# A change to a kernel

A Trainium2 kernel in raw Bass. Each change is traced through the code before it is run; then its result is given, and at the end why.

## The inputs

From the reference program:

~~~python
kernel_name = 'mk_gnn_preln_d4_gnn_r32_9aa2c1'
~~~

The reference program's inputs, by name, type and shape:

~~~text
x: float32 [3125, 256]
src: int32 [50000]
dst: int32 [50000]
edge_attr_5: float32 [50000, 5]
edge_weight: float32 [50000]
L0_gnn_edge_rep: float32 [6250, 256]
L0_gnn_W1: float32 [512, 256]
L0_gnn_g1: float32 [256]
L0_gnn_b1: float32 [256]
L0_gnn_W2a: float32 [256, 512]
L0_gnn_g2a: float32 [512]
L0_gnn_b2a: float32 [512]
L0_gnn_W2b: float32 [512, 256]
L0_gnn_g2b: float32 [256]
L0_gnn_b2b: float32 [256]
L0_gnn_epsilon: float32 []
L1_gnn_lin0_w: float32 [256, 256]
L1_gnn_lin0_b: float32 [256]
L1_gnn_conv_w: float32 [3, 256, 256]
L2_gnn_weight: float32 [256, 256]
L2_gnn_attn_l: float32 [4, 64]
L2_gnn_attn_r: float32 [4, 64]
L3_gnn_W1: float32 [256, 256]
L3_gnn_b1: float32 [256]
L3_gnn_W2: float32 [256, 256]
L3_gnn_b2: float32 [256]
L3_gnn_wa1: float32 [256]
L3_gnn_ba1: float32 [1]
L3_gnn_wa2: float32 [256]
L3_gnn_ba2: float32 [1]
~~~

## The kernel

This version passes the check below. Parts that the changes do not touch are left out, as marked.

~~~python
from contextlib import ExitStack
import concourse.bass as bass
from concourse import mybir
# ... lines 4 to 9 stand in the diff
N = 3125
E = 50000
H = 256
NT = -(-N // P)
NP = NT * P
LAST = N - (NT - 1) * P
BLK = 448
NB = -(-N // BLK)
LD = NB * BLK
JH = H // P
# ... lines 20 to 23 left out
PER = -(-E // P)
# ... lines 25 to 28 left out
SPARE = NP * LD
MROWS = NP + P
COPIES = 3
HEADS = 4
OC = H // HEADS
XW = H + 2 * HEADS
GROUPS = ((0, 4), (4, 3))
RING = 3
RINGW = 4 * BLK
ALPHA = 0.9
VECS = (("g2a", 4), ("b2a", 4), ("g2b", 2), ("b2b", 2), ("lin0_b", 2), ("ab1", 2), ("wa1", 2))
V0 = {name: sum(n for _, n in VECS[:k]) for k, (name, _) in enumerate(VECS)}
LOADS = 6 + len(VECS) + 3
WP2 = 4
WTAIL = (CH - NHALF * WP2) // (2 * HALF)
assert WTAIL * 2 * HALF + NHALF * WP2 == CH
# ... lines 45 to 50 stand in the diff
    return chain_per(j % COPIES) * i + j // COPIES
def chain_total(c):
    return chain_per(c) * ITER
class Signal:
    def __init__(self, sem):
        self.sem, self.n, self.extra = sem, 0, 0
    def on(self, ins, by=1):
        ins.then_inc(self.sem, by)
        self.n += by
        return self.n + self.extra
def wait(eng, sem, value):
    if isinstance(value, int) and value <= 0:
        return
    eng.wait_ge(sem, value)
def loop(eng, count, body, signals=()):
# ... lines 66 to 68 left out
    with eng.Fori(1, count) as i:
# ... lines 70 to 72 left out
    for s in signals:
        assert s.n == start[s] + 2 * per[s]
        s.extra = 0
        s.n = start[s] + per[s] * count
def psum_plan():
    tg = [(j, g) for j in range(JH) for g in range(-(-NT // 4))]
    pairs = [(g,) for g in range(-(-NT // 2))]
    dense = [(b0, j, b) for b0, nb in GROUPS for j in range(JH) for b in range(b0, b0 + nb)]
# ... lines 81 to 96 left out
    for li in range(3):
# ... lines 98 to 108 left out
def gnn_kernel(nc, x, src, dst, edge_weight, edge_rep, W1, g1, b1, W2a, g2a, b2a, W2b, g2b, b2b,
# ... lines 110 to 112 left out
    number = {(s, k): g for g, (s, k, _) in enumerate(plan)}
    nth, seen = [], {"A": 0, "V": 0}
    for _, _, who in plan:
        seen[who] += 1
        nth.append(seen[who])
    with ExitStack() as ctx:
        def sb(name, shape, dt=F32):
            return ctx.enter_context(nc.sbuf_tensor(name, shape, dt))
        def sem(name):
            return ctx.enter_context(nc.semaphore(name))
# ... lines 123 to 125 left out
        tab_p = nc.dram_tensor("tab_p", (NP, H), F32).ap()
        tab_q = nc.dram_tensor("tab_q", (NP, H), F32).ap()
        zbuf = nc.dram_tensor("zbuf", (P, CH, H), F32).ap()
        msum = [nc.dram_tensor(f"msum{c}", (MROWS, H), F32).ap() for c in range(COPIES)]
        tab_x = nc.dram_tensor("tab_x", (NP, XW), F32).ap()
        tab_l = nc.dram_tensor("tab_l", (NP, HEADS), F32).ap()
# ... lines 132 to 138 stand in the diff
                n *= d
            v = reg[:, at:at + n]
            if len(dims) == 1:
                return v
            if len(dims) == 2:
                return v.rearrange("p (a b) -> p a b", a=dims[0])
            return v.rearrange("p (a b c) -> p a b c", a=dims[0], b=dims[1])
        RA, RB, RC, RD, RE, RF = (k * W_ for k in range(6))
# ... lines 147 to 153 stand in the diff
        gq = view(at, 2 * HALF, H); at += 2 * HALF * H
        zz = view(at, 2 * HALF, 2 * H); at += 4 * HALF * H
        table = view(at, TC, FIELDS); at += TC * FIELDS
        midx = view(at, TC).bitcast(I32); at += TC
        g1row = view(at, H); at += H
        b1row = view(at, H); at += H
        arow = view(at, H); at += H
        brow = view(at, H); at += H
        assert at <= 6 * W_
        zin = view(RD, 2 * HALF, H)
        mo = view(RD + 2 * HALF * H, 2 * HALF, H)
        p_nat, er_nat, erT = view(RD, NT, H), view(RE, NT, H), view(RF, JH, NP)
        mean_row = view(RE + TC, H)
        tmp_i = view(RE, TC).bitcast(I32)
        zeros = ring_t[:, 0:LD]
        raw_src = ring_t[:, LD:LD + PER].bitcast(I32)
        raw_dst = ring_t[:, LD + PER:LD + 2 * PER].bitcast(I32)
        raw_w = ring_t[:, LD + 2 * PER:LD + 3 * PER]
        at = LD + 3 * PER
        eqm = [ring_t[:, at + k * P:at + (k + 1) * P] for k in range(HALF)]
        eqd = [ring_t[:, at + k * P:at + (k + 1) * P] for k in range(2)]; at += 2 * P
        eqp = [ring_t[:, at + k * P:at + (k + 1) * P] for k in range(2)]; at += 2 * P
        low = [ring_t[:, at + k * P:at + (k + 1) * P] for k in range(2)]; at += 2 * P
# ... lines 177 to 183 stand in the diff
        att = [view(RD + k * RINGW, RINGW) for k in range(2)]
        xj_tmp, oT = view(RD, NT, H), view(RC, JH, NP)
# ... lines 186 to 191 stand in the diff
        w31 = sb("w31", [P, JH, H])
        w32 = sb("w32", [P, JH, H])
        attn = w1[:, 0:2, :]
        attn_tmp = w1[:, 2:4, :]
        ab2row, wa2row = w2b[:, 0, :], w2b[:, 1, :]
# ... lines 197 to 208 left out
        high = sb("high", [P, 2, NT])
# ... lines 210 to 221 left out
        dinv = sb("dinv", [P, NT])
        a2 = sb("a2", [P, NT])
# ... lines 224 to 229 left out
        ps = [ctx.enter_context(nc.psum_tensor(f"ps{k}", [P, 512], F32)) for k in range(8)]
# ... lines 231 to 244 left out
        filled, drained_v, drained_a = sem("filled"), sem("drained_v"), sem("drained_a")
        drained = {"V": drained_v, "A": drained_a}
# ... lines 247 to 257 left out
        z_loaded = [sem(f"z_loaded{h}") for h in range(2)]
        affine, relu_done, m_rows, m_eq, m_sum, m_out, m_prep = (
            sem("affine"), sem("relu_done"), sem("m_rows"), sem("m_eq"), sem("m_sum"), sem("m_out"), sem("m_prep"))
# ... lines 261 to 269 stand in the diff
        exp_in, exp_out = sem("exp_in"), sem("exp_out")
        late_rows, xi_ready, xj_ready, out_t, out_ready, stored = (
            sem("late_rows"), sem("xi_ready"), sem("xj_ready"), sem("out_t"), sem("out_ready"), sem("stored"))
        row_free, tail0 = sem("row_free"), sem("tail0")
        def nat(d, rows=NP):
            return d[0:(NT - 1) * P].rearrange("(t p) c -> p t c", p=P)
        def bcast(v, n):
            return v.unsqueeze(2).to_broadcast([v.shape[0], v.shape[1], n])
        def empty_bank(eng, g, also=()):
            eng.wait_ge(filled, g + 1)
            return ps[g % 8]
        def tiles_of(key, per):
            return range(key[-1] * per, min(NT, key[-1] * per + per))
        dense_last = {}
        passes = ["agg0", "agg10", "agg11", "agg12", "agg3"]
        for pi, name in enumerate(passes):
            for gi, (b0, nb) in enumerate(GROUPS):
                dense_last[pi, gi] = number[name, (b0, JH - 1, b0 + nb - 1)]
        def tile_seq(pi, gi, t):
            return (pi * 2 + gi) * NT + t
        def uses_before(q):
# ... lines 291 to 302 stand in the diff
            sp.wait_ge(memset_done, 1)
            for dst_t, dram, s in ((x_nat, x, x_loaded), (er_nat, edge_rep[0:N], er_loaded)):
# ... lines 305 to 307 left out
                if s is x_loaded:
# ... lines 309 to 313 left out
            def zero_matrix(m, done):
                rows = m[0:SPARE].rearrange("(t p c) o -> p t (c o)", p=P, c=LD)
                for t in range(NT):
                    sp.dma_start(rows[:, t, :], zeros[:, :]).then_inc(done, 16)
                sp.dma_start(m[SPARE:SPARE + P], zeros[:, 0:1]).then_inc(done, 16)
            zero_matrix(counts, zeroed_c)
            for tab in (tab_p, tab_q):
                sp.dma_start(tab[N:NP], zeros[0:NP - N, 0:H]).then_inc(tables_stored, 16)
            for k, (tab, nat_t) in enumerate(((tab_p, p_nat), (tab_q, g_nat))):
# ... lines 323 to 329 left out
            sp.dma_start(w2a[:, :, :], W2a.rearrange("(j p) n -> p j n", p=P)).then_inc(w_loaded, 16)
            sp.dma_start(w2b[:, :, :], W2b.rearrange("(j p) n -> p j n", p=P)).then_inc(w_loaded, 16)
# ... lines 332 to 341 left out
            for m in msum:
                rows = m.rearrange("(p a) c -> p (a c)", p=P)
                width = MROWS * H // P // 4
                for a in range(4):
                    sp.dma_start(rows[:, a * width:(a + 1) * width], zeros[:, 0:width]).then_inc(zeroed_w, 16)
# ... lines 347 to 369 left out
            for c, r in enumerate((RB, RE, RF)):
                sp.dma_start(view(r, NT, H), msum[c][0:NP].rearrange("(t p) c -> p t c", p=P)).then_inc(en_loaded, 16)
            def stream(pi):
                rows = counts_rows if pi in (0, 4) else weights_rows
                for gi, (b0, nb) in enumerate(GROUPS):
                    for t in range(NT):
# ... lines 376 to 382 left out
                        if q >= RING:
                            wait_tile_used(sp, q - RING)
                        sp.dma_start(ring[q % RING][:, 0:nb * BLK],
                                     rows[t * P:(t + 1) * P, b0 * BLK:(b0 + nb) * BLK]).then_inc(ring_full[q % RING], 16)
            for pi in range(4):
                stream(pi)
                if pi == 0:
                    sp.wait_ge(filled, number["Q", (12,)] + 1)
                    sp.dma_start(attn[:, 0, :], attn_l.rearrange("h d -> (h d)").unsqueeze(0).to_broadcast([P, H])).then_inc(gat_loaded, 16)
                    sp.dma_start(attn[:, 1, :], attn_r.rearrange("h d -> (h d)").unsqueeze(0).to_broadcast([P, H])).then_inc(gat_loaded, 16)
            sp.wait_ge(drained_a, nth[number["xt", (NT - 1,)]])
            sp.dma_start(tab_x.rearrange("(t p) c -> p t c", p=P), xt_nat).then_inc(xt_stored, 16)
            sp.dma_start(tab_l.rearrange("(t p) c -> p t c", p=P), xt_nat[:, :, H:H + HEADS]).then_inc(xt_stored, 16)
            sp.wait_ge(filled, number["h3", (JH - 1, NB - 1)] + 1)
# ... lines 397 to 400 left out
            sp.dma_start(nat(out), x_nat[:, 0:NT - 1, :]).then_inc(stored, 16)
            sp.dma_start(out[(NT - 1) * P:(NT - 1) * P + 48], x_nat[0:48, NT - 1, :]).then_inc(stored, 16)
            sp.dma_start(out[(NT - 1) * P + 48:N], x_nat[48:LAST, NT - 1, :]).then_inc(stored, 16)
            sp.wait_ge(stored, 48)
        @block.gpsimd
        def _(pool):
# ... lines 407 to 416 left out
            pool.iota(rank[:, 2:3], [[0, 1]], base=NP, channel_multiplier=1, allow_small_or_imprecise_dtypes=True).then_inc(consts_ready, 1)
# ... lines 418 to 454 left out
            def messages(i):
                for h in range(2):
                    n = 2 * i + h
                    for c in range(COPIES):
                        last = max(j for j in range((h + 1) * HALF) if j % COPIES == c)
                        wait(pool, m_added[c], 16 * (chain_before(i, last) + 1 - chain_per(c)))
# ... lines 461 to 500 left out
        def _(act):
            act_step = Signal(ctx.enter_context(nc.semaphore("act_step")))
            def emptied(ins):
                ins.then_inc(drained_a, 1)
            def layernorm(k):
                def apply(q):
                    act.wait_ge(ln_scale, k * (NT // LG) + q + 1)
                    for t in range(q * LG, (q + 1) * LG):
                        act.activation(g_nat[:, t, :], x_nat[:, t, :], ACT.Relu, bias=sc[:, 3, t:t + 1],
                                       scale=sc[:, 2, t:t + 1]).then_inc(ln_out, 1)
                for q in range(NT // LG):
                    act.wait_ge(ln_var, k * (NT // LG) + q + 1)
                    ts = slice(q * LG, (q + 1) * LG)
                    act.activation(sc[:, 1, ts], sc[:, 0, ts], ACT.Sqrt).then_inc(ln_std, 1)
# ... lines 515 to 517 left out
            def copy_pairs(stage, dest):
                for g in range(-(-NT // 2)):
                    q = number[stage, (g,)]
                    bank = empty_bank(act, q)
                    ts = tiles_of((g,), 2)
# ... lines 523 to 526 left out
            act.wait_ge(drained_v, nth[number["hT", (JH - 1, 6)]])
# ... lines 528 to 545 left out
            def sums(i):
                for h in range(2):
                    n = 2 * i + h
                    for k in range(HALF):
# ... lines 550 to 553 left out
                        act.activation(mo[:, j, :], sum_bank[j % 2][:, 0:H], ACT.Copy).then_inc(m_out, 1)
# ... lines 555 to 561 left out
            for h in range(2):
                for k in range(HALF):
                    j = h * HALF + k
                    c = 2 * HALF * i + j
                    act.wait_ge(m_sum, c + 1)
                    act.wait_ge(m_added[j % COPIES], 16 * (chain_before(i, j) + 1 - chain_per(j % COPIES)))
# ... lines 568 to 574 stand in the diff
                for j in range(nj):
                    for b in range(NB):
                        bank = empty_bank(act, number[stage, (j, b)])
                        emptied(act.activation(dest[:, j, b * BLK:(b + 1) * BLK], bank[:, 0:BLK], ACT.Copy))
# ... lines 579 to 582 left out
                for j in range(nj):
                    act.activation(dest[:, j, 0:LD], dest[:, j, 0:LD], ACT.Relu, bias=sc[:, 3, j:j + 1],
                                   scale=sc[:, 2, j:j + 1]).then_inc(bnn_relu, 1)
# ... lines 586 to 588 left out
            act.wait_ge(filled, number["h3", (JH - 1, NB - 1)] + 1)
            for j in range(JH):
                for b in range(NB):
# ... lines 592 to 597 stand in the diff
                emptied(act.activation(xt_nat[:, t, :], bank[:, 0:XW], ACT.Copy))
            act.wait_ge(exp_in, 1)
            act.activation(al[:, :, :], al[:, :, :], ACT.Exp).then_inc(exp_out, 1)
            layernorm(3)
            for j in range(JH):
                for b in range(NB):
                    bank = empty_bank(act, number["xi", (j, b)])
                    emptied(act.activation(xiT[:, j, b * BLK:(b + 1) * BLK], bank[:, 0:BLK], ACT.Identity,
                                           bias=vec[:, V0["ab1"] + j:V0["ab1"] + j + 1]))
            for b in range(NB):
                bank = empty_bank(act, number["a1", (b,)])
                emptied(act.activation(a1row[:, b * BLK:(b + 1) * BLK], bank[:, 0:BLK], ACT.Identity,
# ... lines 610 to 625 stand in the diff
                if g >= 8:
                    who = plan[g - 8][2]
                    pe.wait_ge(drained[who], nth[g - 8])
                return ps[g % 8]
            def to_T(stage, src_nat, done, base):
                for j in range(JH):
                    for gi in range(-(-NT // 4)):
                        bank = open_bank(number[stage, (j, gi)])
                        ts = tiles_of((gi,), 4)
                        for t in ts:
                            if done is not None:
                                pe.wait_ge(done, base + t + 1)
                            m = pe.transpose(bank[:, (t - ts[0]) * P:(t - ts[0] + 1) * P],
                                             src_nat[:, t, j * P:(j + 1) * P], ident[:, :])
                        m.then_inc(filled, 1)
            def node_rows(stage, lhs, rhs, width=H, per=2, nk=JH, base=0, block_ready=None):
                for gi in range(-(-NT // per)):
                    bank = open_bank(number[stage, (gi,)])
                    ts = tiles_of((gi,), per)
                    if block_ready:
                        wait_block(block_ready, min(NB - 1, ((ts[-1] + 1) * P - 1) // BLK))
                    for t in ts:
# ... lines 648 to 651 left out
                    m.then_inc(filled, 1)
            def wait_block(name, b):
                for b0, nb in GROUPS:
                    if b0 <= b < b0 + nb:
                        pe.wait_ge(drained_v, nth[number[name, (b0, JH - 1, b)]])
            def node_cols(stage, w, rhs, nj, nk, ready=None, block_ready=None):
                for j in range(nj):
                    for b in range(NB):
                        bank = open_bank(number[stage, (j, b)])
                        if block_ready and j == 0:
                            wait_block(block_ready, b)
                        for k in range(nk):
                            if ready is not None and j == 0 and b == 0:
                                pe.wait_ge(*ready(k))
                            m = pe.matmul(bank[:, 0:BLK], w[:, k, j * P:(j + 1) * P], rhs[:, k, b * BLK:(b + 1) * BLK],
                                          start=(k == 0), stop=(k == nk - 1))
                        m.then_inc(filled, 1)
            def back(stage, src_T):
                for gi in range(-(-NT // 2)):
                    bank = open_bank(number[stage, (gi,)])
                    ts = tiles_of((gi,), 2)
                    for t in ts:
                        for j in range(JH):
# ... lines 675 to 705 stand in the diff
            pe.wait_ge(drained_v, nth[number["hT", (JH - 1, 6)]])
            node_rows("P", gT, w1)
            pe.wait_ge(er_loaded, 48)
            to_T("erT", er_nat, None, 0)
            pe.wait_ge(drained_v, nth[number["erT", (JH - 1, 6)]])
            node_rows("Q", erT, w1, base=JH)
            for k, nat_t in enumerate((p_nat, g_nat)):
                bank = open_bank(number["mean", (k,)])
                pe.wait_ge(drained_a, nth[number["P" if k == 0 else "Q", (12,)]])
                for t in range(NT):
                    m = pe.matmul(bank[:, 0:H], ones[:, :], nat_t[:, t, :], start=(t == 0), stop=(t == NT - 1))
                m.then_inc(filled, 1)
            g = number["mean", (1,)]
            pe.wait_ge(drained_v, nth[g])
            pe.wait_ge(drained_a, nth[number["Q", (12,)]])
            cnt_bank, deg_bank, stat_bank = ps[2], ps[3], ps[4]
            pe.wait_ge(memset_done, 3)
            pe.matmul(deg_bank[:, 0:NT], junk[:, :], ones[:, 0:NT], start=True, stop=False, skip_group_check=True)
            pe.matmul(stat_bank[:, :], junk[:, :], x_nat[:, 0:2, :], start=True, stop=False, skip_group_check=True)
# ... lines 725 to 781 left out
            def m_row(n, h, k):
                wait(pe, m_eq, rows_value(n - 1, k))
# ... lines 784 to 791 stand in the diff
            pe.wait_ge(bnn_relu, 3 * JH)
            pe.wait_ge(tail0, 1)
            back("back0", h3T)
            to_T("gT1", g_nat, ln_out, NT)
            pe.wait_ge(drained_v, nth[number["gT1", (JH - 1, 6)]])
            node_cols("x0", lin0, gT, JH, JH)
            pe.wait_ge(drained_a, nth[number["x0", (JH - 1, NB - 1)]])
            pe.wait_ge(sup_tail, 1)
            back("x0n", x0T)
            for gi in range(-(-NT // 4)):
                bank = open_bank(number["dinv", (gi,)])
                ts = tiles_of((gi,), 4)
                for t in ts:
                    m = pe.matmul(bank[:, (t - ts[0]) * P:(t - ts[0] + 1) * P],
# ... lines 806 to 812 stand in the diff
            to_T("gT2", g_nat, ln_out, 2 * NT)
            pe.wait_ge(drained_v, nth[number["gT2", (JH - 1, 6)]])
            pe.wait_ge(gat_w_ready, 1)
            node_rows("xt", gT, gatw, width=XW, per=1)
            to_T("gT3", g_nat, ln_out, 3 * NT)
            pe.wait_ge(drained_v, nth[number["gT3", (JH - 1, 6)]])
            node_cols("xi", w31, gT, JH, JH)
            pe.wait_ge(xi_ready, 1)
            for b in range(NB):
                bank = open_bank(number["a1", (b,)])
                for k in range(JH):
                    m = pe.matmul(bank[:, 0:BLK], vec[:, V0["wa1"] + k:V0["wa1"] + k + 1].to_broadcast([P, P]),
# ... lines 825 to 831 stand in the diff
        @block.vector
        def _(v):
            step = Signal(ctx.enter_context(nc.semaphore("dve_step")))
            loop_signals = [step]
            def do(ins):
                v.wait_ge(step.sem, step.on(ins))
            def emptied(ins):
                ins.then_inc(drained_v, 1)
            def after(g):
                v.wait_ge(drained_v, nth[g])
            def layernorm(k, ready=lambda q: None):
                def scales(q):
                    ts = slice(q * LG, (q + 1) * LG)
                    v.wait_ge(ln_std, k * (NT // LG) + q + 1)
                    do(v.reciprocal(sc[:, 2, ts], sc[:, 1, ts]))
                    v.scalar_tensor_tensor(sc[:, 3, ts], mv[:, ts, 0], -1.0, sc[:, 2, ts], ALU.mult, ALU.mult).then_inc(ln_scale, 1)
                for q in range(NT // LG):
                    ready(q)
                    ts = slice(q * LG, (q + 1) * LG)
                    for t in range(q * LG, (q + 1) * LG):
                        last = v.bn_stats(stats[:, t, :], x_nat[:, t, :])
                    do(last)
                    for t in range(q * LG, (q + 1) * LG):
                        last = v.bn_aggr(mv[:, t, :], stats[:, t, :])
                    do(last)
                    v.tensor_scalar(sc[:, 0, ts], mv[:, ts, 1], BN_EPS, None, ALU.add).then_inc(ln_var, 1)
# ... lines 858 to 860 left out
            def copy_T(stage, dest):
                for j in range(JH):
                    for gi in range(-(-NT // 4)):
                        bank = empty_bank(v, number[stage, (j, gi)])
                        ts = tiles_of((gi,), 4)
                        emptied(v.tensor_copy(dest[:, j, ts[0] * P:(ts[-1] + 1) * P], bank[:, 0:len(ts) * P]))
            def pair_bank(stage, gi):
                bank = empty_bank(v, number[stage, (gi,)])
                ts = tiles_of((gi,), 2)
                return slice(ts[0], ts[-1] + 1), bank[:, 0:len(ts) * H].rearrange("p (t c) -> p t c", c=H)
            def add_pairs(stage):
                for gi in range(-(-NT // 2)):
                    ts, got = pair_bank(stage, gi)
# ... lines 874 to 883 left out
            for k, nat_t in enumerate((p_nat, g_nat)):
                bank = empty_bank(v, number["mean", (k,)])
                v.tensor_scalar(mean_row, bank[:, 0:H], 1.0 / N, None, ALU.mult).then_inc(drained_v, 1)
                after(number["mean", (k,)])
                v.tensor_tensor(nat_t, nat_t, mean_row.unsqueeze(1).to_broadcast([P, NT, H]), ALU.subtract).then_inc(centred, 1)
                v.wait_ge(centred, k + 1)
            v.wait_ge(raw_ready, 96)
            v.wait_ge(filled, number["Q", (12,)] + 1)
# ... lines 892 to 915 left out
            def equal(n, h, k):
# ... lines 917 to 925 left out
                v.scalar_tensor_tensor(eqp[s], bank[:, 0:P], slot[:, h, k, 0:1], eqd[s], ALU.is_equal,
                                       ALU.mult).then_inc(eq_ready, 1)
# ... lines 928 to 930 left out
            def cells(n, h):
# ... lines 932 to 934 left out
                got = ps[2][:, 0:2 * HALF].rearrange("p (k f) -> p k f", f=2)
# ... lines 936 to 992 left out
            def m_half(n, h, i_of):
                wait(v, m_sum, HALF * (n - 1))
                v.tensor_copy(mslot[:, h, :], table[:, bass.ds(HALF * n, HALF), 1]).then_inc(m_prep, 1)
                hs = slice(h * HALF, (h + 1) * HALF)
                wait(v, z_loaded[h], 16 * (i_of + 1))
                do(v.tensor_tensor(zin[:, hs, :], zin[:, hs, :], arow.unsqueeze(1).to_broadcast([P, HALF, H]), ALU.mult))
# ... lines 999 to 1013 left out
            loop(v, ITER - 1, phase2, loop_signals)
            m_equal(ITER - 1, 0)
# ... lines 1016 to 1032 stand in the diff
                        v.wait_ge(drained_a, nth[number[stage, (j, b)]])
                        last = v.bn_stats(stats[:, j * NB + b, :], src_T[:, j, b * BLK:min(N, (b + 1) * BLK)])
                do(last)
                for j in range(nj):
                    last = v.bn_aggr(mv[:, j, :], stats[:, j * NB:(j + 1) * NB, :])
                do(last)
# ... lines 1039 to 1041 left out
                do(v.tensor_tensor(sc[:, 2, 0:nj], sc[:, 2, 0:nj], vec[:, V0[gam]:V0[gam] + nj], ALU.mult))
                do(v.tensor_tensor(sc[:, 3, 0:nj], mv[:, 0:nj, 0], sc[:, 2, 0:nj], ALU.mult))
                v.tensor_tensor(sc[:, 3, 0:nj], vec[:, V0[bet]:V0[bet] + nj], sc[:, 3, 0:nj], ALU.subtract).then_inc(bnn_scale, 1)
            v.memset(h3T[:, :, LD:NP], 0.0).then_inc(tail0, 1)
            add_pairs("back0")
            layernorm(1)
            copy_T("gT1", gT)
# ... lines 1049 to 1086 stand in the diff
                for j in range(JH):
                    do(v.tensor_tensor(attn_tmp[:, 0, :], gatw[:, j, 0:H], attn[:, side, :], ALU.mult))
                    do(v.tensor_reduce(gatw[:, j, H + side * HEADS:H + (side + 1) * HEADS],
# ... lines 1090 to 1096 left out
            do(v.scalar_tensor_tensor(al[:, :, :], al[:, :, :], 0.01, al[:, :, :], ALU.mult, ALU.max))
            do(v.tensor_reduce(am[:, 0, :], al[:, :, :], AX_X, ALU.max))
            v.tensor_tensor(al[:, :, :], al[:, :, :], bcast(am[:, 0, :], HEADS), ALU.subtract).then_inc(exp_in, 1)
# ... lines 1100 to 1102 left out
            do(v.tensor_tensor(al[:, :, :], al[:, :, :], bcast(am[:, 1, :], HEADS), ALU.mult))
            for hd in range(HEADS):
                last = v.tensor_tensor(mix[:, :, hd * OC:(hd + 1) * OC], xt_edge[:, :, hd * OC:(hd + 1) * OC],
                                       al[:, :, hd:hd + 1].to_broadcast([P, NT, OC]), ALU.mult)
            do(last)
            do(v.tensor_tensor(mix[:, :, 0:2 * OC], mix[:, :, 0:2 * OC], mix[:, :, 2 * OC:H], ALU.add))
            do(v.tensor_tensor(mix[:, :, 0:OC], mix[:, :, 0:OC], mix[:, :, OC:2 * OC], ALU.add))
            for hd in range(HEADS):
                last = v.tensor_tensor(x_nat[:, :, hd * OC:(hd + 1) * OC], x_nat[:, :, hd * OC:(hd + 1) * OC],
                                       mix[:, :, 0:OC], ALU.add)
            do(last)
# ... lines 1114 to 1116 left out
            do(v.tensor_tensor(x_nat, x_nat, g_nat, ALU.add))
            for j in range(JH):
                for b in range(NB):
                    v.wait_ge(drained_a, nth[number["xi", (j, b)]])
                    bs = slice(b * BLK, (b + 1) * BLK)
                    last = v.scalar_tensor_tensor(xiT[:, j, bs], xiT[:, j, bs], 0.2, xiT[:, j, bs], ALU.mult, ALU.max)
            last.then_inc(xi_ready, 1)
            v.wait_ge(gat_loaded, 64)
            for gi in range(-(-NT // 2)):
                ts, got = pair_bank("xj", gi)
# ... lines 1127 to 1133 stand in the diff
            v.tensor_scalar(a2[:, :], a2[:, :], epsc[:, 2:3], None, ALU.add).then_inc(xj_ready, 1)
            def drain_out(gi):
                b0, nb = GROUPS[gi]
                for j in range(JH):
# ... lines 1138 to 1154 stand in the diff
            v.memset(stats[:, 0, 0:1], 0.0).then_inc(out_ready, 1)
_INS = ['x', 'src', 'dst', 'edge_weight', 'L0_gnn_edge_rep', 'L0_gnn_W1', 'L0_gnn_g1', 'L0_gnn_b1', 'L0_gnn_W2a',
        'L0_gnn_g2a', 'L0_gnn_b2a', 'L0_gnn_W2b', 'L0_gnn_g2b', 'L0_gnn_b2b', 'L0_gnn_epsilon', 'L1_gnn_lin0_w',
# ... lines 1158 to 1176 left out
~~~

## The check

Each version is built for the chip and then run in the instruction-level simulator with its race detector on. The run must end, and the outputs must be finite and agree with the reference within bounds. A version can fail by a data race, a semaphore race, a deadlock, NaN or inf, wrong values, a read of memory that it has not written, or a refusal by the build. The simulator fills memory that was never written with NaN and refuses most reads of bytes that still belong to an earlier tile. The race detector takes semaphore waits and drains, with what follows from them, as order. Queue order serves between TensorE's matmuls and transposes, except in the row-tile case below; on another engine it does not order a compute instruction's write after an earlier compute instruction's read, whatever the distance. It also counts as data races, when nothing orders them, two engines on one PSUM bank and 32-partition quadrant, reads included; two matmuls from different row tiles of one tiling mode into one bank and quadrant; and two Pool instructions in which different Q7 cores both read or both write the same 16 partitions, the cores being counted from each operand's start partition. A wait on an engine's compute instruction covers its earlier compute instructions. Most reads of SBUF or PSUM bytes last written under another tensor's name are refused, padding included.

## Change 1, to the kernel above

~~~diff
--- before.py
+++ after.py
@@ -4,6 +4,7 @@
 ALU = mybir.AluOpType
 ACT = mybir.ActivationFunctionType
 F32 = mybir.dt.float32
+F32R = mybir.dt.float32r
 I32 = mybir.dt.int32
 AX_X = mybir.AxisListType.X
 P = 128
@@ -45,6 +46,7 @@
 LAG = 3
 NPAIR = -(-NT // 2)
 LG = 5
+NSPLIT = NT // LG
 def chain_per(c):
     return len([j for j in range(2 * HALF) if j % COPIES == c])
 def chain_before(i, j):
@@ -132,7 +134,10 @@
         counts_rows = counts[0:SPARE].rearrange("(r c) o -> r (c o)", c=LD)
         weights_rows = weights[0:SPARE].rearrange("(r c) o -> r (c o)", c=LD)
         W_ = NT * H
+        reg_at = -(-nc.sbuf_base // 32) * 32
         reg = sb("reg", [P, 6 * W_])
+        def rounded(name, at, n):
+            return nc.alloc_sbuf_tensor_at(name, [P, n], F32R, offset=reg_at + 4 * at)
         def view(at, *dims):
             n = 1
             for d in dims:
@@ -147,7 +152,9 @@
         x_nat = view(RA, NT, H)
         g_nat = view(RB, NT, H)
         gT = view(RC, JH, NP)
+        ring_at = -(-nc.sbuf_base // 32) * 32
         ring_t = sb("ring", [P, RING * RINGW])
+        ring_r = nc.alloc_sbuf_tensor_at("ring_r", [P, RING * RINGW], F32R, offset=ring_at)
         ring = [ring_t[:, k * RINGW:(k + 1) * RINGW] for k in range(RING)]
         at = RD
         gp = view(at, 2 * HALF, H); at += 2 * HALF * H
@@ -177,7 +184,11 @@
         junk = ring_t[:, at:at + P]; at += P
         assert at <= RING * RINGW
         uT, h2T, h3T = view(RD, JH, NP), view(RE, 2 * JH, NP), view(RD, JH, NP)
-        xs, supT, x0T, dinv_row = view(RC, NT, H), view(RD, JH, NP), view(RE, JH, NP), view(RF, LD)
+        lhs_at = ((RB, RE), (RB, RC), (RB, RC), (RB, RC), (RB, RE))
+        DR = (NB - 1) * BLK
+        rows_at = ((RF + DR, RF + DR + RINGW),) * 4 + ((RF + LD, RD + 2 * RINGW),)
+        assert DR + 2 * RINGW <= W_ and LD + RINGW <= W_ and 3 * RINGW <= W_
+        supT, x0T, dinv_row = view(RD, JH, NP), view(RE, JH, NP), view(RF, DR)
         xt_nat, xt_edge = view(RD, NT, XW), view(RD + NT * XW, NT, XW)
         mix = view(RD, NT, H)
         xiT, xj_nat, a1row = view(RD, JH, NP), view(RE, NT, H), view(RF, LD)
@@ -186,6 +197,9 @@
         w1 = sb("w1", [P, 2 * JH, H])
         w2a = sb("w2a", [P, JH, 2 * H])
         w2b = sb("w2b", [P, 2 * JH, H])
+        w2a_flat = w2a[:, :, :].rearrange("p a b -> p (a b)")
+        dinv_end = w2a_flat[:, 0:BLK]
+        out_pair = [w2a_flat[:, BLK:BLK + 2 * H].rearrange("p (t c) -> p t c", c=H), w2b[:, 2:4, :]]
         lin0 = sb("lin0", [P, JH, H])
         conv = sb("conv", [P, 3 * JH, H])
         gatw = sb("gatw", [P, JH, XW])
@@ -261,9 +275,11 @@
         m_added = [sem(f"m_added{c}") for c in range(COPIES)]
         en_loaded, en_ready = sem("en_loaded"), sem("en_ready")
         ring_full = [sem(f"ring_full{k}") for k in range(RING)]
-        ring_used, att_sig, att_ready, att_used = sem("ring_used"), sem("att_sig"), sem("att_ready"), sem("att_used")
+        ring_used, att_sig, att_mul = sem("ring_used"), sem("att_sig"), sem("att_mul")
+        rows_high, rows_low = sem("rows_high"), sem("rows_low")
+        lhs_in, lhs_high, lhs_low = sem("lhs_in"), sem("lhs_high"), sem("lhs_low")
         bnn_var, bnn_std, bnn_scale, bnn_relu = sem("bnn_var"), sem("bnn_std"), sem("bnn_scale"), sem("bnn_relu")
-        xs_ready, sup_tail = sem("xs_ready"), sem("sup_tail")
+        sup_tail = sem("sup_tail")
         gat_w_ready, xt_stored, gi_ready, gat_loaded, edge_l, edge_x = (
             sem("gat_w_ready"), sem("xt_stored"), sem("gi_ready"), sem("gat_loaded"), sem("edge_l"), sem("edge_x"))
         gi_cleared = sem("gi_cleared")
@@ -291,12 +307,50 @@
             return q + 1 - (q + 1) // NT
         FIRST3 = tile_seq(4, 0, 0)
         def wait_tile_used(eng, q):
-            if q >= FIRST3:
-                eng.wait_ge(att_ready, q - FIRST3 + 1)
-            elif q % NT == NT - 1:
+            if q % NT == NT - 1:
                 eng.wait_ge(filled, dense_last[q // NT // 2, q // NT % 2] + 1)
             else:
                 eng.wait_ge(ring_used, uses_before(q))
+        lhs_r = {at: rounded(f"lhs_r{at // W_}", at, W_) for at in sorted({at for pair in lhs_at for at in pair})}
+        rows_r = {at: rounded(f"rows_r{k}", at, RINGW) for k, at in enumerate(sorted({at for pair in rows_at for at in pair}))}
+        def lhs_split(pi, part):
+            return lhs_r[lhs_at[pi][part]][:, :].rearrange("p (t c) -> p t c", c=H)
+        def rows_split(pi, q):
+            return rows_r[rows_at[pi][q % 2]][:, :]
+        def low_part(q):
+            return ring_r[:, q % RING * RINGW:(q % RING + 1) * RINGW]
+        def lhs_step(pi, s):
+            return {0: 0, 2: NSPLIT, 3: NSPLIT + NPAIR, 4: NSPLIT + 2 * NPAIR}[pi] + s + 1
+        def high_rows(pi, gi, t):
+            q = tile_seq(pi, gi, t)
+            w = GROUPS[gi][1] * BLK
+            if pi == 4:
+                nc.scalar.wait_ge(att_mul, q - FIRST3 + 1)
+            else:
+                nc.scalar.wait_ge(ring_full[q % RING], 16 * (q // RING + 1))
+            if q >= 2:
+                wait_tile_used(nc.scalar, q - 2)
+            out_v = rows_split(pi, q)[:, 0:w]
+            if pi in (0, 4):
+                nc.scalar.activation(out_v, ring[q % RING][:, 0:w], ACT.Copy).then_inc(rows_high, 1)
+            else:
+                nc.scalar.activation(out_v, ring[q % RING][:, 0:w], ACT.Identity,
+                                     scale=dinv[:, t:t + 1]).then_inc(rows_high, 1)
+        def low_rows(pi, gi, t):
+            q = tile_seq(pi, gi, t)
+            w = GROUPS[gi][1] * BLK
+            tile = ring[q % RING][:, 0:w]
+            nc.vector.wait_ge(rows_high, q + 1)
+            if pi in (0, 4):
+                nc.vector.tensor_tensor(low_part(q)[:, 0:w], tile, rows_split(pi, q)[:, 0:w].bitcast(F32), ALU.subtract).then_inc(rows_low, 1)
+            else:
+                nc.vector.scalar_tensor_tensor(low_part(q)[:, 0:w], tile, dinv[:, t:t + 1], rows_split(pi, q)[:, 0:w].bitcast(F32),
+                                               ALU.mult, ALU.subtract).then_inc(rows_low, 1)
+        def low_group(pi, gi, skip, drain=None):
+            for t in range(skip, NT):
+                if t == 2 and drain:
+                    drain()
+                low_rows(pi, gi, t)
         block = ctx.enter_context(nc.Block())
         @block.sync
         def _(sp):
@@ -568,7 +622,19 @@
                     act.activation(mo[:, j, :], sum_bank[j % 2][:, 0:H], ACT.Copy).then_inc(m_out, 1)
                 if h == 0:
                     relu_half(NHALF - 1, 1)
-            act.wait_ge(en_ready, 1)
+            def high_lhs(pi, s, dest, got):
+                act.wait_ge(lhs_in, lhs_step(pi, s))
+                act.activation(dest, got, ACT.Copy).then_inc(lhs_high, 1)
+            def high_steps(pi):
+                for s in range(NSPLIT):
+                    ts = slice(s * LG, (s + 1) * LG)
+                    high_lhs(pi, s, lhs_split(pi, 0)[:, ts, :], view(lhs_at[pi][1], NT, H)[:, ts, :])
+            def high_pass(pi, skip):
+                for gi in range(len(GROUPS)):
+                    for t in range(skip if gi == 0 else 0, NT):
+                        high_rows(pi, gi, t)
+            high_steps(0)
+            high_pass(0, 0)
             for stage, dest, nj in (("h2", h2T, 2 * JH), ("h3", h3T, JH)):
                 if stage == "h3":
                     act.wait_ge(filled, number["h2", (2 * JH - 1, NB - 1)] + 1)
@@ -592,6 +658,16 @@
                     bank = empty_bank(act, number["x0", (j, b)])
                     emptied(act.activation(x0T[:, j, b * BLK:(b + 1) * BLK], bank[:, 0:BLK], ACT.Relu,
                                            bias=vec[:, V0["lin0_b"] + j:V0["lin0_b"] + j + 1]))
+            for t in range(2):
+                high_rows(1, 0, t)
+            for li in range(3):
+                for gi in range(NPAIR) if li else ():
+                    ts = slice(2 * gi, min(NT, 2 * gi + 2))
+                    high_lhs(1 + li, gi, lhs_split(1, 0)[:, ts, :], out_pair[gi % 2][:, 0:ts.stop - ts.start, :])
+                high_pass(1 + li, 2)
+                if li < 2:
+                    for t in range(2):
+                        high_rows(2 + li, 0, t)
             layernorm(2)
             for t in range(NT):
                 bank = empty_bank(act, number["xt", (t,)])
@@ -610,16 +686,18 @@
                                        bias=epsc[:, 1:2]))
             act.wait_ge(xj_ready, 1)
             act.wait_ge(drained_a, nth[number["a1", (NB - 1,)]])
-            u = 0
-            for b0, nb in GROUPS:
-                for t in range(NT):
-                    if u >= 2 and (u - 2) % NT == NT - 1:
-                        act.wait_ge(filled, dense_last[4, (u - 2) // NT] + 1)
-                    elif u >= 2:
-                        act.wait_ge(att_used, uses_before(u - 2))
-                    act.activation(att[u % 2][:, 0:nb * BLK], a1row[:, b0 * BLK:(b0 + nb) * BLK], ACT.Sigmoid,
-                                   bias=a2[:, t:t + 1]).then_inc(att_sig, 1)
-                    u += 1
+            high_steps(4)
+            def sigmoid(u):
+                if u >= 2:
+                    act.wait_ge(att_mul, u - 1)
+                t, (b0, nb) = u % NT, GROUPS[u // NT]
+                act.activation(att[u % 2][:, 0:nb * BLK], a1row[:, b0 * BLK:(b0 + nb) * BLK], ACT.Sigmoid,
+                               bias=a2[:, t:t + 1]).then_inc(att_sig, 1)
+            sigmoid(0)
+            for u in range(len(GROUPS) * NT):
+                if u + 1 < len(GROUPS) * NT:
+                    sigmoid(u + 1)
+                high_rows(4, u // NT, u % NT)
         @block.tensor
         def _(pe):
             def open_bank(g):
@@ -675,31 +753,32 @@
                             o = (t - ts[0]) * H + j * P
                             m = pe.transpose(bank[:, o:o + P], src_T[:, j, t * P:(t + 1) * P], ident[:, :])
                     m.then_inc(filled, 1)
-            def dense(pi, lhs, ready=None):
+            def dense(pi):
                 name = passes[pi]
                 for gi, (b0, nb) in enumerate(GROUPS):
                     for t in range(NT):
                         q = tile_seq(pi, gi, t)
-                        u = q - FIRST3
-                        if ready is not None and gi == 0:
-                            pe.wait_ge(*ready(t))
-                        if pi == 4:
-                            pe.wait_ge(att_ready, u + 1)
-                            rows = att[u % 2]
-                        else:
-                            pe.wait_ge(ring_full[q % RING], 16 * (q // RING + 1))
-                            rows = ring[q % RING]
+                        if gi == 0:
+                            if pi == 1:
+                                pe.wait_ge(drained_v, nth[number["x0n", (t // 2,)]])
+                            else:
+                                pe.wait_ge(lhs_low, lhs_step(pi, t // LG if pi in (0, 4) else t // 2))
+                        pe.wait_ge(rows_low, q + 1)
+                        high, low = rows_split(pi, q), low_part(q)
                         for j in range(JH):
-                            for b in range(b0, b0 + nb):
-                                g = number[name, (b0, j, b)]
-                                bank = open_bank(g) if t == 0 else ps[g % 8]
-                                m = pe.matmul(bank[:, 0:BLK], lhs[:, t, j * P:(j + 1) * P],
-                                              rows[:, (b - b0) * BLK:(b - b0 + 1) * BLK],
-                                              start=(t == 0), stop=(t == NT - 1))
-                                if t == NT - 1:
-                                    m.then_inc(filled, 1)
+                            lhs = [lhs_split(pi, part)[:, t, j * P:(j + 1) * P] for part in range(2)]
+                            for part, rows in ((0, high), (0, low), (1, high)):
+                                for b in range(b0, b0 + nb):
+                                    g = number[name, (b0, j, b)]
+                                    first = t == 0 and part == 0 and rows is high
+                                    last = t == NT - 1 and part == 1
+                                    bank = open_bank(g) if first else ps[g % 8]
+                                    m = pe.matmul(bank[:, 0:BLK], lhs[part], rows[:, (b - b0) * BLK:(b - b0 + 1) * BLK],
+                                                  start=first, stop=last)
+                                    if last:
+                                        m.then_inc(filled, 1)
                         if t < NT - 1:
-                            m.then_inc(att_used if pi == 4 else ring_used, 1)
+                            m.then_inc(ring_used, 1)
             pe.wait_ge(consts_ready, 8)
             to_T("hT", g_nat, ln_out, 0)
             pe.wait_ge(w1_loaded, 16)
@@ -784,8 +863,7 @@
                 pe.matmul(row_slot(k)[:, 0:P], mslot[:, h, k:k + 1].to_broadcast([P, P]), ident[:, :],
                           start=True, stop=True).then_inc(m_rows, 1)
             loop(pe, ITER, phase2)
-            pe.wait_ge(en_ready, 1)
-            dense(0, g_nat)
+            dense(0)
             pe.wait_ge(w_loaded, 16 * LOADS)
             node_cols("h2", w2a, uT, 2 * JH, JH, block_ready="agg0")
             node_cols("h3", w2b, h2T, JH, 2 * JH, ready=lambda k: (bnn_relu, k + 1))
@@ -806,7 +884,7 @@
                                   dinv[:, t:t + 1].to_broadcast([P, P]), ident[:, :], start=True, stop=True)
                 m.then_inc(filled, 1)
             for li in range(3):
-                dense(1 + li, xs, lambda t: (xs_ready, li * NPAIR + t // 2 + 1))
+                dense(1 + li)
                 if li == 0:
                     pe.wait_ge(conv_loaded, 16)
                 node_rows(f"cv{li}", supT, conv, base=li * JH, block_ready=f"agg1{li}")
@@ -825,7 +903,7 @@
                                   xiT[:, k, b * BLK:(b + 1) * BLK], start=(k == 0), stop=(k == JH - 1))
                 m.then_inc(filled, 1)
             node_rows("xj", gT, w32)
-            dense(4, xj_nat)
+            dense(4)
             pe.wait_ge(drained_v, nth[dense_last[4, 1]])
             pe.wait_ge(out_t, 1)
             back("back3", oT)
@@ -1016,17 +1094,37 @@
             m_half(NHALF - 1, 1, ITER - 1)
             m_equal(ITER - 1, 1)
             v.wait_ge(en_loaded, 48)
-            do(v.tensor_tensor(g_nat, g_nat, view(RE, NT, H), ALU.add))
-            v.tensor_tensor(g_nat, g_nat, view(RF, NT, H), ALU.add).then_inc(en_ready, 1)
+            def low_lhs(pi, s, ts, got):
+                v.wait_ge(lhs_high, lhs_step(pi, s))
+                v.tensor_tensor(lhs_split(pi, 1)[:, ts, :], got, lhs_split(pi, 0)[:, ts, :].bitcast(F32),
+                                ALU.subtract).then_inc(lhs_low, 1)
+            def low_step(pi, s):
+                ts = slice(s * LG, (s + 1) * LG)
+                low_lhs(pi, s, ts, view(lhs_at[pi][1], NT, H)[:, ts, :])
+            def low_pair(pi, gi):
+                ts = slice(2 * gi, min(NT, 2 * gi + 2))
+                low_lhs(pi, gi, ts, out_pair[gi % 2][:, 0:ts.stop - ts.start, :])
+            for s in range(NSPLIT + 1):
+                if s < NSPLIT:
+                    ts = slice(s * LG, (s + 1) * LG)
+                    en = view(RE, NT, H)[:, ts, :]
+                    do(v.tensor_tensor(en, en, g_nat[:, ts, :], ALU.add))
+                    v.tensor_tensor(en, en, view(RF, NT, H)[:, ts, :], ALU.add).then_inc(lhs_in, 1)
+                if s:
+                    low_step(0, s - 1)
             v.wait_ge(w_loaded, 16 * LOADS)
             do(v.tensor_scalar(epsc[:, 3:4], epsc[:, 0:1], 1.0, None, ALU.add))
-            for b0, nb in GROUPS:
+            def drain_agg0(gi):
+                b0, nb = GROUPS[gi]
                 for j in range(JH):
                     for b in range(b0, b0 + nb):
                         bank = empty_bank(v, number["agg0", (b0, j, b)])
                         bs = slice(b * BLK, (b + 1) * BLK)
                         emptied(v.scalar_tensor_tensor(uT[:, j, bs], gT[:, j, bs], epsc[:, 3:4], bank[:, 0:BLK],
                                                        ALU.mult, ALU.add))
+            low_group(0, 0, 0)
+            low_group(0, 1, 0, lambda: drain_agg0(0))
+            drain_agg0(1)
             for r, (stage, src_T, nj, gam, bet) in enumerate((("h2", h2T, 2 * JH, "g2a", "b2a"), ("h3", h3T, JH, "g2b", "b2b"))):
                 for j in range(nj):
                     for b in range(NB):
@@ -1049,38 +1147,62 @@
             v.wait_ge(filled, number["h3", (JH - 1, NB - 1)] + 1)
             v.memset(x0T[:, :, LD:NP], 0.0)
             v.memset(supT[:, :, LD:NP], 0.0).then_inc(sup_tail, 1)
-            for gi in range(-(-NT // 2)):
+            v.wait_ge(filled, number["x0", (JH - 1, NB - 1)] + 1)
+            for gi in range(NPAIR):
                 ts, got = pair_bank("x0n", gi)
-                emptied(v.tensor_copy(g_nat[:, ts, :], got))
+                do(v.tensor_copy(lhs_split(1, 0)[:, ts, :], got))
+                emptied(v.tensor_tensor(lhs_split(1, 1)[:, ts, :], got, lhs_split(1, 0)[:, ts, :].bitcast(F32),
+                                        ALU.subtract))
             for gi in range(-(-NT // 4)):
                 bank = empty_bank(v, number["dinv", (gi,)])
                 o = gi * 4 * P
-                n = min(4 * P, LD - o)
-                emptied(v.tensor_scalar(dinv_row[:, o:o + n], bank[:, 0:n], 1.0 - ALPHA, None, ALU.mult))
+                end = min(o + 4 * P, LD)
+                pieces = [(row, lo, max(o, lo), min(end, hi)) for row, lo, hi in ((dinv_row, 0, DR), (dinv_end, DR, LD))
+                          if max(o, lo) < min(end, hi)]
+                for row, lo, a, z in pieces:
+                    ins = v.tensor_scalar(row[:, a - lo:z - lo], bank[:, a - o:z - o], 1.0 - ALPHA, None, ALU.mult)
+                    if z < end:
+                        do(ins)
+                emptied(ins)
             after(number["dinv", (6,)])
-            def scale_pair(gi):
-                ts = slice(2 * gi, min(NT, 2 * gi + 2))
-                v.tensor_tensor(xs[:, ts, :], g_nat[:, ts, :], bcast(dinv[:, ts], H), ALU.mult).then_inc(xs_ready, 1)
-            v.wait_ge(filled, number["x0", (JH - 1, NB - 1)] + 1)
-            for gi in range(NPAIR):
-                scale_pair(gi)
+            def drain_agg1(li, gi):
+                b0, nb = GROUPS[gi]
+                for j in range(JH):
+                    for b in range(b0, b0 + nb):
+                        bank = empty_bank(v, number[f"agg1{li}", (b0, j, b)])
+                        bs = slice(b * BLK, (b + 1) * BLK)
+                        scale_row = dinv_row[:, bs] if b < NB - 1 else dinv_end
+                        do(v.tensor_tensor(supT[:, j, bs], bank[:, 0:BLK], scale_row, ALU.mult))
+                        emptied(v.scalar_tensor_tensor(supT[:, j, bs], x0T[:, j, bs], ALPHA, supT[:, j, bs],
+                                                       ALU.mult, ALU.add))
+            for t in range(2):
+                low_rows(1, 0, t)
             for li in range(3):
-                for b0, nb in GROUPS:
-                    for j in range(JH):
-                        for b in range(b0, b0 + nb):
-                            bank = empty_bank(v, number[f"agg1{li}", (b0, j, b)])
-                            bs = slice(b * BLK, (b + 1) * BLK)
-                            do(v.tensor_tensor(supT[:, j, bs], bank[:, 0:BLK], dinv_row[:, bs], ALU.mult))
-                            emptied(v.scalar_tensor_tensor(supT[:, j, bs], x0T[:, j, bs], ALPHA, supT[:, j, bs],
-                                                           ALU.mult, ALU.add))
-                for gi in range(-(-NT // 2)):
+                low_group(1 + li, 0, 2)
+                low_group(1 + li, 1, 0, lambda: drain_agg1(li, 0))
+                drain_agg1(li, 1)
+                if li < 2:
+                    for t in range(2):
+                        low_rows(2 + li, 0, t)
+                for gi in range(NPAIR):
                     ts, got = pair_bank(f"cv{li}", gi)
-                    emptied(v.scalar_tensor_tensor(g_nat[:, ts, :], got, 0.0, g_nat[:, ts, :], ALU.max, ALU.add))
+                    n = ts.stop - ts.start
                     if li < 2:
+                        pair = out_pair[gi % 2][:, 0:n, :]
+                        if gi >= 2:
+                            v.wait_ge(lhs_low, lhs_step(2 + li, gi - 2))
+                        emptied(v.scalar_tensor_tensor(pair, got, 0.0, lhs_split(1, 0)[:, ts, :].bitcast(F32), ALU.max, ALU.add))
                         after(number[f"cv{li}", (gi,)])
-                        scale_pair(gi)
-                after(number[f"cv{li}", (12,)])
-            do(v.tensor_tensor(x_nat, x_nat, g_nat, ALU.add))
+                        v.tensor_tensor(pair, pair, lhs_split(1, 1)[:, ts, :].bitcast(F32), ALU.add).then_inc(lhs_in, 1)
+                        if gi:
+                            low_pair(2 + li, gi - 1)
+                    else:
+                        emptied(v.scalar_tensor_tensor(g_nat[:, ts, :], got, 0.0, lhs_split(1, 0)[:, ts, :].bitcast(F32), ALU.max, ALU.add))
+                        after(number[f"cv{li}", (gi,)])
+                        do(v.tensor_tensor(g_nat[:, ts, :], g_nat[:, ts, :], lhs_split(1, 1)[:, ts, :].bitcast(F32), ALU.add))
+                        do(v.tensor_tensor(x_nat[:, ts, :], x_nat[:, ts, :], g_nat[:, ts, :], ALU.add))
+                if li < 2:
+                    low_pair(2 + li, NPAIR - 1)
             layernorm(2)
             v.wait_ge(gat_loaded, 32)
             for side in range(2):
@@ -1127,7 +1249,11 @@
                 n = ts.stop - ts.start
                 emptied(v.tensor_tensor(xj_nat[:, ts, :], got, ab2row.unsqueeze(1).to_broadcast([P, n, H]), ALU.add))
             after(number["xj", (12,)])
-            do(v.scalar_tensor_tensor(xj_nat, xj_nat, 0.2, xj_nat, ALU.mult, ALU.max))
+            for s in range(NSPLIT):
+                ts = slice(s * LG, (s + 1) * LG)
+                v.scalar_tensor_tensor(xj_nat[:, ts, :], xj_nat[:, ts, :], 0.2, xj_nat[:, ts, :], ALU.mult,
+                                       ALU.max).then_inc(lhs_in, 1)
+            v.wait_ge(lhs_in, lhs_step(4, NSPLIT - 1))
             v.wait_ge(filled, number["a1", (NB - 1,)] + 1)
             do(v.tensor_tensor(xj_tmp, xj_nat, wa2row.unsqueeze(1).to_broadcast([P, NT, H]), ALU.mult))
             do(v.tensor_reduce(a2[:, :], xj_tmp, AX_X, ALU.add))
@@ -1138,17 +1264,21 @@
                     for b in range(b0, b0 + nb):
                         bank = empty_bank(v, number["agg3", (b0, j, b)])
                         emptied(v.tensor_copy(oT[:, j, b * BLK:(b + 1) * BLK], bank[:, 0:BLK]))
-            u = 0
-            for gi, (b0, nb) in enumerate(GROUPS):
-                for t in range(NT):
-                    q = tile_seq(4, gi, t)
-                    v.wait_ge(att_sig, u + 1)
-                    v.wait_ge(ring_full[q % RING], 16 * (q // RING + 1))
-                    v.tensor_tensor(att[u % 2][:, 0:nb * BLK], att[u % 2][:, 0:nb * BLK], ring[q % RING][:, 0:nb * BLK],
-                                    ALU.mult).then_inc(att_ready, 1)
-                    u += 1
-                    if t == 1 and gi == 1:
-                        drain_out(0)
+            for s in range(NSPLIT):
+                low_step(4, s)
+            def count_att(u):
+                q, w = FIRST3 + u, GROUPS[u // NT][1] * BLK
+                v.wait_ge(att_sig, u + 1)
+                v.wait_ge(ring_full[q % RING], 16 * (q // RING + 1))
+                v.tensor_tensor(ring[q % RING][:, 0:w], att[u % 2][:, 0:w], ring[q % RING][:, 0:w],
+                                ALU.mult).then_inc(att_mul, 1)
+            count_att(0)
+            for u in range(len(GROUPS) * NT):
+                if u + 1 < len(GROUPS) * NT:
+                    count_att(u + 1)
+                low_rows(4, u // NT, u % NT)
+                if u == NT + 1:
+                    drain_out(0)
             drain_out(1)
             v.memset(oT[:, :, LD:NP], 0.0).then_inc(out_t, 1)
             add_pairs("back3")
~~~

### Trace

1. Hunks in order.
- `F32R`, `NSPLIT`.
- `reg_at`, `rounded`, `ring_r`: float32r tensors over `reg` and `ring`.
- `lhs_at`, `rows_at`, `DR`; `xs` removed; `dinv_row` shortened.
- `dinv_end`, `out_pair` in `w2a`, `w2b`.
- New semaphores `att_mul`, `rows_high/low`, `lhs_in/high/low`; `att_ready`, `att_used`, `xs_ready` removed.
- `wait_tile_used` loses its pass-4 branch; `high_rows`, `low_rows`, `low_group` added.
- ACT: `en_ready` wait replaced by splits; splits for passes 1 to 3; `sigmoid`.
- PE: `dense` issues three matmuls per block; `en_ready` wait removed.
- DVE: `en` sums, `drain_agg0`, x0n split, dinv pieces, `drain_agg1`, cv pairs, xj steps, `count_att`.

2. Numbers: NT=25, NP=3200, NB=7, LD=3136, W_=6400, RINGW=1792, DR=2688, NSPLIT=5, NPAIR=13, FIRST3=200. The assert gives 6272, 4928 and 5376, each at most 6400. `out_pair[0]` ends at column 960 of 1024. The aliases take no new space.

3. Operands. ACT and DVE write float32r into SBUF; both matmul operands are float32r; DVE reads them through `.bitcast(F32)`. Each DVE instruction has at most one PSUM input. Output is 448 columns, within one bank. The Trainium skill does not say whether ACT may write float32r; this stays open.

4. Counts. `lhs_in`, `lhs_high`, `lhs_low` each get 5 (pass 0), 13 (li=0), 13 (li=1), 5 (pass 4). `lhs_step` bases 0, 5, 18, 31 match. `rows_high` and `rows_low` rise once per q in order 0..249. `ring_used` now also rises in pass 4: `uses_before(200)` = 201-8 = 193, and 8 groups of 24 plus one is 193.

5. `en_ready` is still declared but no longer incremented. Both printed waits on it are removed. Lines 376 to 382 of `stream` are left out.

6. Pass 0. Does ACT overwrite RB or RF early? `high_lhs` writes RB[ts] after `lhs_in`, which follows `do(... en, g_nat ...)`. `high_rows` writes RF+2688 onward only after `high_steps(0)` waited `lhs_in` ≥ 5, the last read of `view(RF)`. `low_lhs` reads RE[ts] last written as `reg`, then writes it as `lhs_r4` after `lhs_high`; PE reads `lhs_r4` after `lhs_low`.

7. Ring and row slots. DMA writes `ring` 0:w; ACT and DVE read it as `ring`; DVE writes `ring_r` 0:w after `rows_high`; PE reads `ring_r` after `rows_low`. The refill waits on `wait_tile_used(sp, q - RING)`, a PE increment behind both reads, and rewrites 0:w under `ring`. Row slot q%2 is rewritten after `wait_tile_used(nc.scalar, q - 2)`.

8. Can the group boundary lock? PE at q=25 opens banks that need group 0 drained, which DVE does at `t == 2`. Before that, `low_rows` 25 needs high 25 (tile 23 used, ring refill after tile 22); low 26 needs high 26 (`filled` of tile 24). Neither needs tile 25. High 27 needs tile 25, which follows the drain. The chain has no cycle.

9. Flags. `first` holds only for t=0, part 0, high rows, once per (j, b) bank; `last` at t=24, part 1, in order j then b, which is the plan's `dense` order, so `filled` numbers are unchanged.

10. Pass 1 start. `high_rows(1,0,0)` writes RF+2688, part of `h2T`; ACT has already waited on `filled` for the last h3 bank. It reads `dinv`, whose writer is left out. PE reads `dinv` after x0 with only `sup_tail`, `drained_a` and bank drains added, and the DVE lines in that stretch do not write `dinv`; ACT waits on `filled` for x0, so it inherits the same order. DVE writes RB and RC after `filled` for the last x0 bank, the last PE read of `gT`; PE waits on `drained_v` of x0n pair t//2.

11. dinv pieces. gi=4: 2048..2560, one piece. gi=5: 2560..2688 into `dinv_row` with `do`, 2688..3072 into `dinv_end[0:384]`. gi=6: 3072..3136 into `dinv_end[384:448]`. All 448 columns are written; `w2a` was last read by h2, behind the h3 `filled` wait. `dinv_row` ends where the row slot begins.

12. cv pairs, li=0. `low_rows` 100, 101 need tile 98 used and tile 99 filled, both earlier than the cv matmuls. gi=0 writes `out_pair[0]`, `after`, add, `lhs_in`=6. gi=2 waits `lhs_low` ≥ 6, issued at gi=1 by `low_pair(2, 0)`. ACT overwrites RB[ts] after `lhs_in`, behind DVE's read and the cv `filled` that follows PE's dense reads. `low_pair` overwrites RC[ts] through `lhs_high`. At li=1, gi=0, the previous reader `low_pair(2, 12)` is covered: PE waited `lhs_low` ≥ 18 at t=24 before the cv bank filled. At gi=12, n=1 on both engines.

13. li=2 writes `g_nat[ts]` as `reg` over all 25 tiles, reading `lhs_r1` in place, with `after` and `do` between dependents. `layernorm(2)` rewrites it after those. `copy_T("gT2")` rewrites RC over 3200 columns per j, so no `lhs_r2` bytes are read as `reg`. `x0T` and `xj_nat` are fully rewritten; `h2T` is read only up to LD, which is written.

14. Pass 4. Slots RF+3136..4928 lie past `a1row`; RD+3584..5376 lie past `att`. `xj_tmp` reads end under `do` before `xj_ready`, which ACT waits on. `low_step(4, s)` overwrites `xj_nat` after that `do` and after `lhs_high`. `sigmoid(2)` waits `att_mul` ≥ 1, the reader of `att[0]`. DVE order: count 0, count 1, low 0, count 2, low 1, count 3; count 3 needs ring 203, hence tile 200, which needs only low 0. At u=26: count 27 needs tile 224 filled, low 26 likewise, then `drain_out(0)`; count 28 needs tile 225, released by that drain.

15. Values. `dinv[:, t]` moves from the left operand to the rows; both have node t·128+p on the partition, the contracted index, so the product is unchanged. High·high + high·low + low·high drops only low·low. The residual is high plus low. The `en` sum is only reordered. Padded nodes: zero rows times `dinv` need it finite, as zero `x0T` padding times `dinv` did.

16. Weighing. No printed line gives a race, a cycle, or a read under a stale name. What remains open is the build's treatment of the float32r aliases and the unprinted `stream` lines. The riskiest new access is DVE's in-place write of `ring_r` over `ring`, closed by `nc.vector.wait_ge(rows_high, q + 1)` and, for the refill, `wait_tile_used(sp, q - RING)`. The version is expected to pass.

Verdict before the run: it passes the check (chance of passing: 66 in 100).

### Result

The version passed the check.

## Why change 1 passed

A near version read memory that it had not written, or went out of bounds:

~~~text
RuntimeError: Attempt to read data for sbuf tensor reg (id: 6) accessed memory that's potentially conflicting with
  - lhs_r1_50 (line 140, 
~~~

From that version to this one (the hunks that bear on the fault; 2 others are left out):

~~~diff
--- before.py
+++ after.py
@@ -314,10 +314,6 @@
         lhs_r = {at: rounded(f"lhs_r{at // W_}", at, W_) for at in sorted({at for pair in lhs_at for at in pair})}
         rows_r = {at: rounded(f"rows_r{k}", at, RINGW) for k, at in enumerate(sorted({at for pair in rows_at for at in pair}))}
-        def lhs_part(pi, part):
-            return view(lhs_at[pi][part], NT, H)
         def lhs_split(pi, part):
             return lhs_r[lhs_at[pi][part]][:, :].rearrange("p (t c) -> p t c", c=H)
-        def rows_part(pi, q):
-            return view(rows_at[pi][q % 2], RINGW)
         def rows_split(pi, q):
             return rows_r[rows_at[pi][q % 2]][:, :]
@@ -347,7 +343,7 @@
             nc.vector.wait_ge(rows_high, q + 1)
             if pi in (0, 4):
-                nc.vector.tensor_tensor(low_part(q)[:, 0:w], tile, rows_part(pi, q)[:, 0:w], ALU.subtract).then_inc(rows_low, 1)
+                nc.vector.tensor_tensor(low_part(q)[:, 0:w], tile, rows_split(pi, q)[:, 0:w].bitcast(F32), ALU.subtract).then_inc(rows_low, 1)
             else:
-                nc.vector.scalar_tensor_tensor(low_part(q)[:, 0:w], tile, dinv[:, t:t + 1], rows_part(pi, q)[:, 0:w],
+                nc.vector.scalar_tensor_tensor(low_part(q)[:, 0:w], tile, dinv[:, t:t + 1], rows_split(pi, q)[:, 0:w].bitcast(F32),
                                                ALU.mult, ALU.subtract).then_inc(rows_low, 1)
         def low_group(pi, gi, skip, drain=None):
@@ -1101,9 +1097,9 @@
             def low_lhs(pi, s, ts, got):
                 v.wait_ge(lhs_high, lhs_step(pi, s))
-                v.tensor_tensor(lhs_split(pi, 1)[:, ts, :], got, lhs_part(pi, 0)[:, ts, :],
+                v.tensor_tensor(lhs_split(pi, 1)[:, ts, :], got, lhs_split(pi, 0)[:, ts, :].bitcast(F32),
                                 ALU.subtract).then_inc(lhs_low, 1)
             def low_step(pi, s):
                 ts = slice(s * LG, (s + 1) * LG)
-                low_lhs(pi, s, ts, lhs_part(pi, 1)[:, ts, :])
+                low_lhs(pi, s, ts, view(lhs_at[pi][1], NT, H)[:, ts, :])
             def low_pair(pi, gi):
                 ts = slice(2 * gi, min(NT, 2 * gi + 2))
@@ -1156,5 +1152,5 @@
                 ts, got = pair_bank("x0n", gi)
                 do(v.tensor_copy(lhs_split(1, 0)[:, ts, :], got))
-                emptied(v.tensor_tensor(lhs_split(1, 1)[:, ts, :], got, lhs_part(1, 0)[:, ts, :],
+                emptied(v.tensor_tensor(lhs_split(1, 1)[:, ts, :], got, lhs_split(1, 0)[:, ts, :].bitcast(F32),
                                         ALU.subtract))
             for gi in range(-(-NT // 4)):
@@ -1196,13 +1192,13 @@
                         if gi >= 2:
                             v.wait_ge(lhs_low, lhs_step(2 + li, gi - 2))
-                        emptied(v.scalar_tensor_tensor(pair, got, 0.0, lhs_part(1, 0)[:, ts, :], ALU.max, ALU.add))
+                        emptied(v.scalar_tensor_tensor(pair, got, 0.0, lhs_split(1, 0)[:, ts, :].bitcast(F32), ALU.max, ALU.add))
                         after(number[f"cv{li}", (gi,)])
-                        v.tensor_tensor(pair, pair, lhs_part(1, 1)[:, ts, :], ALU.add).then_inc(lhs_in, 1)
+                        v.tensor_tensor(pair, pair, lhs_split(1, 1)[:, ts, :].bitcast(F32), ALU.add).then_inc(lhs_in, 1)
                         if gi:
                             low_pair(2 + li, gi - 1)
                     else:
-                        emptied(v.scalar_tensor_tensor(g_nat[:, ts, :], got, 0.0, g_nat[:, ts, :], ALU.max, ALU.add))
+                        emptied(v.scalar_tensor_tensor(g_nat[:, ts, :], got, 0.0, lhs_split(1, 0)[:, ts, :].bitcast(F32), ALU.max, ALU.add))
                         after(number[f"cv{li}", (gi,)])
-                        do(v.tensor_tensor(g_nat[:, ts, :], g_nat[:, ts, :], lhs_part(1, 1)[:, ts, :], ALU.add))
+                        do(v.tensor_tensor(g_nat[:, ts, :], g_nat[:, ts, :], lhs_split(1, 1)[:, ts, :].bitcast(F32), ALU.add))
                         do(v.tensor_tensor(x_nat[:, ts, :], x_nat[:, ts, :], g_nat[:, ts, :], ALU.add))
                 if li < 2:
~~~

The change lays float32r tensors (`lhs_r*`, `rows_r*`, `ring_r`) over bytes of `reg` and `ring`. The check refuses most reads of bytes last written under another tensor's name; the rule comes from the check's description and the message. Most reads of those bytes must therefore use the name of the last writer.

The first exposed place is `low_lhs` in pass 0. `high_lhs` writes `lhs_split(pi, 0)`, and `lhs_at[0][0]` is RB, so the tensor is `lhs_r1` (RB // W_ = 1). The version holds because `low_lhs` reads those bytes as `lhs_split(pi, 0)[:, ts, :].bitcast(F32)`, the writer's own tensor.

The near version read `lhs_part(pi, 0)`, that is `view(lhs_at[pi][part], NT, H)`, a view of `reg` over the same bytes. The message matches: a read of `reg` conflicting with `lhs_r1_50`. It names no instruction; `low_step(0, 0)` is likely the one, being the first such read in DVE's order. `rows_part`, the x0n subtraction and the cv reads of `lhs_part` and `g_nat` had the same mismatch later (not run that far).

In the hunks shown, the near version had the same addresses and the same waits (two other hunks are left out), so there the difference concerns names only. How the chip rounds a float32r write is not run.

The trace in hindsight. The forecast was right. Steps 3, 6, 7 and 13 decided it: they followed the writer's name for each alias and found the reads going through `.bitcast(F32)`. Step 16 named the `ring_r` overwrite as riskiest, while the near version broke on a read of the bytes of `lhs_r1`, likely the one in `low_lhs`, which step 6 did not single out. Step 5 rested on the left-out `stream` lines, step 10 on the left-out writer of `dinv`. The result settles that the build accepts the aliases and ACT's float32r writes, and that `stream` does not hang in the simulator.

To carry over. When a change lays a second tensor of another dtype over an existing SBUF tensor, list for each read of those bytes the name under which they were last written, and check that the read uses that tensor (a bitcast of it) and not a view of the original.
